# A change to a kernel

A Trainium2 kernel in raw Bass. Each change is traced through the code before it is run; then its result is given, and at the end why.

## The inputs

From the reference program:

~~~python
kernel_name = 'mk_xattn_ffn_d4_seqx_r8_8cd1f0'
~~~

The reference program's inputs, by name, type and shape:

~~~text
x: float32 [16, 128, 256]
ctx_2048: float32 [16, 128, 256]
L0_xattn_encoding: float32 [2, 1, 1, 256, 8]
L0_xattn_Wq: float32 [128, 128]
L0_xattn_bq: float32 [128]
L0_xattn_Wk: float32 [128, 128]
L0_xattn_bk: float32 [128]
L0_xattn_Wv: float32 [128, 128]
L0_xattn_bv: float32 [128]
L0_xattn_Wm: float32 [128, 128]
L0_xattn_bm: float32 [128]
L0_ffn_w_fc: float32 [1024, 256]
L0_ffn_w_proj: float32 [256, 1024]
L1_ffn_gate_w: float32 [32, 256]
L1_ffn_w_gate_up: float32 [32, 256, 352]
L1_ffn_w_down: float32 [32, 176, 256]
L1_ffn_ws_gate_up: float32 [256, 704]
L1_ffn_ws_down: float32 [352, 256]
L2_xattn_Wq: float32 [256, 256]
L2_xattn_Wk: float32 [64, 256]
L2_xattn_Wv: float32 [64, 256]
L2_xattn_Wfc: float32 [256, 256]
L2_xattn_bfc: float32 [256]
L2_ffn_gate_w: float32 [8, 256]
L2_ffn_gate_b: float32 [8]
L2_ffn_W1: float32 [8, 128, 256]
L2_ffn_W2: float32 [8, 256, 128]
L2_ffn_W3: float32 [8, 128, 256]
L2_ffn_Ws1: float32 [128, 256]
L2_ffn_Ws2: float32 [256, 128]
L2_ffn_Ws3: float32 [128, 256]
L3_xattn_ln_w: float32 [256]
L3_xattn_ln_b: float32 [256]
L3_xattn_wq: float32 [2048, 256]
L3_xattn_wq_scale: float32 []
L3_xattn_q_in_scale: float32 [256]
L3_xattn_wqx: float32 [2048, 256]
L3_xattn_wqx_scale: float32 []
L3_xattn_qx_in_scale: float32 [256]
L3_xattn_wk: float32 [1024, 256]
L3_xattn_wk_scale: float32 []
L3_xattn_k_in_scale: float32 [256]
L3_xattn_wv: float32 [1024, 256]
L3_xattn_wv_scale: float32 []
L3_xattn_v_in_scale: float32 [256]
L3_xattn_w_kv_x: float32 [2048, 256]
L3_xattn_qln_w: float32 [128]
L3_xattn_qln_b: float32 [128]
L3_xattn_kln_w: float32 [128]
L3_xattn_kln_b: float32 [128]
L3_xattn_qxln_w: float32 [128]
L3_xattn_qxln_b: float32 [128]
L3_xattn_kxln_w: float32 [128]
L3_xattn_kxln_b: float32 [128]
L3_xattn_wproj: float32 [256, 4096]
L3_xattn_proj_w_scale: float32 []
L3_xattn_proj_in_scale: float32 []
L3_xattn_proj_smooth: float32 [4096]
L3_ffn_wg: float32 [32, 256]
L3_ffn_w1: float32 [32, 256, 96]
L3_ffn_v1: float32 [32, 256, 96]
L3_ffn_w2: float32 [32, 96, 256]
~~~

## The kernel

This version passes the check below. Parts that the changes do not touch are left out, as marked.

~~~python
from contextlib import ExitStack
import numpy as np
import concourse.bass as bass
from concourse import mybir
F32 = mybir.dt.float32
BF16 = mybir.dt.bfloat16
I32 = mybir.dt.int32
F32R = mybir.dt.float32r
ALU = mybir.AluOpType
ACT = mybir.ActivationFunctionType
AX = mybir.AxisListType
RMAX = bass.bass_isa.ReduceOp.absmax
B, S, D = 16, 128, 256
P = 128
T = B * S
# ... lines 16 to 27 left out
                def _(sp):
                    for s in self.sems:
                        sp.sem_clear(s)
        self.ctx.close()
    def sb(self, name, shape, dt=F32):
        return self.ctx.enter_context(self.nc.sbuf_tensor(f"{self.name}_{name}", shape, dt))
    def ps(self, name, shape, dt=F32):
        return self.ctx.enter_context(self.nc.psum_tensor(f"{self.name}_{name}", shape, dt))
    def sem(self, name):
        s = self.ctx.enter_context(self.nc.semaphore(f"{self.name}_{name}"))
        self.sems.append(s)
        return s
def wait(engine, sem, value):
    if isinstance(value, int) and value <= 0:
        return
    engine.wait_ge(sem, value)
def at_batch(b, k, c):
    if isinstance(b, int):
        return k * b + c
    i, q = b
    return i * (2 * k) + (k * q + c)
def index(b):
    if isinstance(b, int):
        return b
    i, q = b
    return i * 2 + q
def parity(b):
    return b % 2 if isinstance(b, int) else b[1] % 2
def cols(tile, b):
    if isinstance(b, int):
        return tile[:, b, :]
    return tile[:, bass.ds(index(b), 1), :].rearrange("p a n -> p (a n)")
def col(tile, b):
    if isinstance(b, int):
        return tile[:, b:b + 1]
    return tile[:, bass.ds(index(b), 1)]
def row_stats(nc, X, mean, rstd, name, n=D, loads=(), loads_in=None, twice=False):
# ... lines 65 to 75 left out
            def _(sp):
                for dst, src in loads:
                    sp.dma_start(dst, src).then_inc(loads_in, 16)
# ... lines 79 to 96 left out
            def _(pool):
                nc.gpsimd.memset(half[:, :], -0.5).then_inc(half_ready, 1)
                pool.wait_ge(half_ready, 1)
                pool.wait_ge(var_ready, 1)
                nc.gpsimd.tensor_tensor(rstd[:, :], var[:, :], half[:, :], ALU.pow)
QUERY_PARTS = [0, 1, 2, 0, 1, 0]
KEY_PARTS = [0, 0, 0, 1, 1, 2]
PARTS = 3
I16 = mybir.dt.int16
class Attention:
    WAVES_HELD = 6
    def __init__(self, nc, st, X, name, heads, width, n, halves, scale, lead, stacks, values):
        self.nc, self.st, self.X, self.name = nc, st, X, name
        self.HEADS, self.HD, self.N, self.C = heads, width, n, n // P
# ... lines 111 to 115 left out
        self.W = heads * self.C * n // 1024
        self.QUADS = self.W // 2
        self.scale = scale
# ... lines 119 to 123 left out
        N, C, G = self.N, self.C, self.G
        sb, sem = st.sb, st.sem
# ... lines 126 to 131 left out
        self.ident = sb("ident", [P, P])
# ... lines 133 to 143 left out
        self.on = sb("on", [P, 2, D])
        self.mean = sb("mean", [P, B])
        self.rstd = sb("rstd", [P, B])
# ... lines 147 to 159 left out
        self.high_ready = sem("high_ready")
# ... lines 161 to 168 left out
        self.turned = sem("turned")
# ... lines 170 to 183 left out
        self.added = sem("added")
# ... lines 185 to 263 left out
        columns = part if N == P else slice((k % 2) * 256, (k % 2) * 256 + 256)
# ... lines 265 to 289 left out
        rows = slice(0, 8 * self.TQ)
# ... lines 291 to 363 left out
        rows = 32 * self.G
# ... lines 365 to 385 left out
        rows = (8 if self.HALVES == 2 else PARTS) * self.TQ
# ... lines 387 to 404 left out
        rows = 4 * self.G
# ... lines 406 to 419 left out
def stage_l0_attention(nc, dram, X):
    with Stage(nc, "a0") as st:
        a = Attention(nc, st, X, "a0", heads=16, width=8, n=256, halves=2, scale=1.0 / float(np.sqrt(8.0)), lead=32,
                      stacks=3, values=4)
        W, LEAD, DONE = a.W, a.LEAD, a.DONE
        xn = st.sb("xn", [P, 2, D])
        turn = st.sb("turn", [P, 2, 2, 2, D])
        r = st.sb("r", [P, 2, 2, D])
        parts = st.sb("parts", [P, 2, PARTS, 2, D], BF16)
# ... lines 429 to 440 left out
        summed = st.sem("summed")
# ... lines 442 to 625 left out
def stage_l1_attention(nc, dram, X):
    with Stage(nc, "a1") as st:
        a = Attention(nc, st, X, "a1", heads=8, width=16, n=256, halves=1, scale=0.25, lead=16, stacks=4, values=5)
        W, LEAD, DONE = a.W, a.LEAD, a.DONE
        xn = st.sb("xn", [P, 2, D])
        rest = st.sb("rest", [P, 2, 2, D])
        parts = st.sb("parts", [P, 2, 2, PARTS, 2, D], BF16)
# ... lines 633 to 745 left out
def stage_l2_attention(nc, dram, X):
    with Stage(nc, "a2") as st:
        a = Attention(nc, st, X, "a2", heads=32, width=8, n=128, halves=2, scale=1.0 / float(np.sqrt(8.0)), lead=18,
                      stacks=4, values=5)
        W, LEAD, DONE = a.W, a.LEAD, a.DONE
        xn = st.sb("xn", [P, 2, D])
        xt = st.sb("xt", [P, 2, 2, P])
        r = st.sb("r", [P, 3, D])
        parts = st.sb("parts", [P, 2, PARTS, 3, D], BF16)
# ... lines 755 to 923 left out
def normalised_transposed(nc, dram, X, xnt, ident, gate, name, loads=(), loads_in=None, stats=None):
    with Stage(nc, name) as st:
        mean, rstd = stats or (st.sb("mean", [P, B]), st.sb("rstd", [P, B]))
        xs = st.sb("xs", [P, 2, 4, D])
# ... lines 928 to 930 left out
        turned = st.sem("turned")
# ... lines 932 to 934 left out
            def _(sp):
                sp.dma_start(ident[:, :], dram["ident"]).then_inc(ident_in, 16)
                tile, source, gate_in = gate
                sp.dma_start(tile[:, :, :], source).then_inc(gate_in, 16)
# ... lines 939 to 941 left out
            def _(dve):
                for b in range(B // 4):
                    wait(dve, turned, b - 1)
                    for u in range(4):
                        k = b * 4 + u
                        nc.vector.tensor_scalar(xs[:, b % 2, u, :], X[:, k, :], mean[:, k:k + 1], rstd[:, k:k + 1],
                                                ALU.subtract, ALU.mult).then_inc(rows_ready, 1)
# ... lines 949 to 960 left out
            def _(act):
                for b in range(B // 4):
                    act.wait_ge(turned, b + 1)
                    nc.scalar.copy(xnt[:, :, b * 512:b * 512 + 512], tp[:, b % 2, :, :]).then_inc(taken, 1)
def router_logits(nc, xnt, gate, n_experts, logits, name):
    with Stage(nc, name) as st:
        gw, _, gate_in = gate
# ... lines 968 to 971 left out
            def _(pe):
                pe.wait_ge(gate_in, 16)
                for b in range(B):
                    for c in range(2):
                        last = nc.tensor.matmul(lp[:, b, :], xnt[:, c, b * P:b * P + P], gw[:, c, :],
                                                start=(c == 0), stop=(c == 1))
                last.then_inc(logits_done, 1)
            @block.vector
            def _(dve):
                dve.wait_ge(logits_done, 1)
                nc.vector.tensor_copy(logits[:, :, :], lp[:, :, :])
# ... lines 983 to 989 left out
    runs = [st.sb(name + "_run0", [P, B, n]), st.sb(name + "_run1", [P, B, n])]
# ... lines 991 to 999 left out
    src, step, turn = equal, 1, 0
# ... lines 1001 to 1005 left out
        src, step, turn = dst, 2 * step, 1 - turn
# ... lines 1007 to 1032 left out
def share_of_experts(nc, share, n_experts, ident, sharet, name):
    E = n_experts
    with Stage(nc, name) as st:
        first = st.sb("first", [P, B, E], BF16)
        second = st.sb("second", [P, B, E], BF16)
        rest = st.sb("rest", [P, B, E])
        parts = st.sb("parts", [P, B, P])
# ... lines 1040 to 1042 left out
        turned = st.sem("turned")
        with nc.Block() as block:
            @block.gpsimd
            def _(pool):
                nc.gpsimd.memset(parts[:, :, :], 0.0).then_inc(cleared, 1)
# ... lines 1048 to 1064 left out
            def _(pe):
                pe.wait_ge(parts_ready, 1)
                for b in range(B):
                    last = nc.tensor.transpose(tp[:, b * P:b * P + P], parts[:, b, :], ident[:, :])
                last.then_inc(turned, 1)
# ... lines 1070 to 1072 left out
        self.nc, self.tiles = nc, tiles
# ... lines 1074 to 1078 left out
        self.owner = st.sb("owner", [P, tiles, P], BF16) if owner else None
        self.x_high = st.sb("x_high", [P, 2, 2, 512], F32R)
        self.x_low = st.sb("x_low", [P, 2, 2, 512], F32R)
        self.w_in = st.sem("w_in")
# ... lines 1083 to 1091 left out
            silu = st.sb("silu", [P, 2, 512])
            gated = st.sb("gated", [P, 2, 512])
# ... lines 1094 to 1097 left out
            y_ps = st.ps("y_ps", [P, 4, 512])
# ... lines 1099 to 1107 left out
            silu_ready = st.sem("silu_ready")
            gated_ready = st.sem("gated_ready")
            hidden_ready = st.sem("hidden_ready")
            down_done = st.sem("down_done")
            added = st.sem("added")
# ... lines 1113 to 1116 left out
                def _(sp):
                    for t in range(R, L):
                        sp.wait_ge(w_low_ready, t - R + 1)
                        sp.dma_start(self.raw[:, t % R, :, :, :], self.w13[:, t, :, :, :]).then_inc(raw_in[t % R], 16)
# ... lines 1121 to 1164 left out
                    def down(tb, t):
                        pe.wait_ge(hidden_ready, tb * L + t + 1)
                        if t == 0:
                            wait(pe, added, tb)
                        for k in range(4):
                            last = nc.tensor.matmul(y_ps[:, k, 0:D], hidden[:, t % 2, k * P:k * P + P],
                                                    self.w2[:, t, :], start=(t == 0), stop=(t == L - 1))
                        last.then_inc(down_done, 1)
# ... lines 1173 to 1182 left out
                def _(act):
                    nc.scalar.copy(self.x_high[:, 0, :, :], xnt[:, :, rows(0)]).then_inc(x_high_ready, 1)
                    for tb in range(4):
                        for t in range(L):
                            act.wait_ge(gate_done, tb * L + t + 1)
                            wait(act, gated_ready, tb * L + max(t - 1, 0))
                            nc.scalar.activation(silu[:, t % 2, :], g_ps[:, :], ACT.Silu).then_inc(silu_ready, 1)
# ... lines 1190 to 1216 left out
def stage_l2_experts(nc, dram, X):
    E = 8
# ... lines 1219 to 1222 left out
        ident = st.sb("ident", [P, P])
# ... lines 1224 to 1237 left out
                def _(sp):
                    sp.dma_start(gb[:, :], dram["f2_gate_b"]).then_inc(gb_in, 16)
                @block.scalar
                def _(act):
                    on_act(act)
# ... lines 1243 to 1254 left out
def stage_l3_experts(nc, dram, X):
    E, K, F = 32, 8, 96
    with Stage(nc, "f3") as st:
# ... lines 1258 to 1260 left out
        ident = st.sb("ident", [P, P])
# ... lines 1262 to 1273 left out
                def _(act):
                    on_act(act)
# ... lines 1276 to 1300 left out
def stage_l0_ffn(nc, dram, X):
    HID = 4 * D
    OC = HID // P
    with Stage(nc, "f0") as st:
        mean, rstd = st.sb("mean", [P, B]), st.sb("rstd", [P, B])
# ... lines 1306 to 1312 left out
        scale = st.sb("scale", [P, 4])
        unscale = st.sb("unscale", [P, 4])
        out_scale = st.sb("out_scale", [P, 2])
        ident = st.sb("ident", [P, P])
        w_in = st.sem("w_in")
        row_stats(nc, X, mean, rstd, "f0s", loads=[(wfc[:, :], dram["f0_wfc"]), (wproj[:, :], dram["f0_wproj"]),
                                                   (ident[:, :], dram["ident"])], loads_in=w_in)
        with Stage(nc, "f0q") as qt:
# ... lines 1321 to 1331 left out
            turned = qt.sem("turned")
# ... lines 1333 to 1335 left out
                def _(pool):
                    pool.wait_ge(peak_ready, 1)
                    nc.gpsimd.partition_all_reduce(peak_all[:, 0:3], peak[:, 0:3], P, RMAX).then_inc(peak_known, 1)
# ... lines 1339 to 1388 left out
        with Stage(nc, "f0h") as ht:
# ... lines 1390 to 1394 left out
            with Stage(nc, "f0u") as ut:
# ... lines 1396 to 1398 left out
                with nc.Block() as block:
# ... lines 1400 to 1416 left out
                    def _(act):
                        with act.Fori(0, OC // 2) as i:
                            for u in range(2):
                                act.wait_ge(h_done, i * 2 + (u + 1))
                                nc.scalar.activation(hid[:, bass.ds(i * 2 + u, 1), :].rearrange("p a n -> p (a n)"),
                                                     h_ps[:, u, :], ACT.Relu, scale=out_scale[:, 0:1]).then_inc(h_taken, 1)
                    @block.vector
                    def _(dve):
                        with dve.Fori(0, OC) as i:
                            dve.wait_ge(h_taken, i + 1)
                            nc.vector.tensor_reduce(peaks[:, bass.ds(i, 1)], hid[:, bass.ds(i, 1), :], AX.XY, ALU.max)
            PAIRS = B // 2
            with Stage(nc, "f0d") as dt:
                y_ps = dt.ps("y_ps", [P, 2, 2, 512])
# ... lines 1431 to 1436 left out
                y_done = dt.sem("y_done")
                y_added = dt.sem("y_added")
                with nc.Block() as block:
                    @block.gpsimd
                    def _(pool):
                        pool.wait_ge(peak_ready, 1)
                        nc.gpsimd.partition_all_reduce(peak_all[:, 3:4], peak[:, 3:4], P, RMAX).then_inc(peak_known, 1)
                    @block.vector
                    def _(dve):
# ... lines 1446 to 1454 left out
                        def quantise(b):
# ... lines 1456 to 1463 left out
                            wait(dve, y_done, at_batch(b, 1, -1))
                            nc.vector.tensor_tensor(hid8[:, parity(b), :, :], h, m, ALU.subtract).then_inc(hid_ready, 1)
                            nc.vector.drain()
                        def add(b):
                            dve.wait_ge(y_done, at_batch(b, 1, 1))
# ... lines 1469 to 1483 left out
                    def _(act):
                        act.wait_ge(unscale_ready, 1)
                        def square(b):
# ... lines 1487 to 1490 left out
                            nc.scalar.activation(scaled[:, parity(b), :, :], h, ACT.Identity,
                                                 scale=unscale[:, 3:4]).then_inc(squared, 1)
# ... lines 1493 to 1495 left out
                    def _(pe):
                        def product(b):
# ... lines 1498 to 1504 left out
                            last.then_inc(y_done, 1)
# ... lines 1506 to 1510 left out
def lay_out_experts(v, a):
# ... lines 1512 to 1515 left out
        tiles = -(-units // P)
# ... lines 1517 to 1537 left out
    a["f3_w"] = packed(flat_units(v["L3_ffn_w1"]), flat_units(v["L3_ffn_v1"]), v["L3_ffn_w2"].reshape(-1, D))
    a["f3_owner"] = owners(32, 96)
    a["f1_gate"] = chunked(v["L1_ffn_gate_w"].T)
    gu = v["L1_ffn_w_gate_up"].reshape(32, 2, P, 352).transpose(2, 0, 1, 3).reshape(P, 32, 704)
    down = np.zeros((P, 32, 2, D), np.float32)
    down[:88] = v["L1_ffn_w_down"].reshape(32, 2, 88, D).transpose(2, 0, 1, 3)
    a["f1_w"] = np.concatenate([gu, down.reshape(P, 32, 512)], 2)
# ... lines 1545 to 1547 left out
    a["f1_before"] = (token[:, None] < token[None, :]).astype(np.float32)
    a["f1_ones"] = np.ones((P, P), np.float32)
    a["f1_places"] = np.broadcast_to(np.arange(1, CAPACITY + 1, dtype=np.float32), (P, CAPACITY))
    place = np.full((P, 1), -1.0, np.float32)
    owner = np.zeros((P, 16, P), np.float32)
    for u in range(2):
        place[64 * u:64 * u + CAPACITY, 0] = np.arange(1, CAPACITY + 1)
# ... lines 1555 to 1566 stand in the diff
        mean, rstd = st.sb("mean", [P, B]), st.sb("rstd", [P, B])
        place1 = st.sb("place1", [P, B, E])
# ... lines 1569 to 1576 stand in the diff
        with Stage(nc, "f1r") as rt:
            logits = rt.sb("logits", [P, B, E])
            probs = rt.sb("probs", [P, B, E])
            chosen = rt.sb("chosen", [P, B, E])
            group_top = rt.sb("group_top", [P, B, G])
            keep = rt.sb("keep", [P, B, G])
            before = rt.sb("before", [P, P])
            ones = rt.sb("ones", [P, P])
            totals = [rt.sb("totals0", [P, B, E]), rt.sb("totals1", [P, B, E])]
            valid = rt.sb("valid", [P, B, E])
            earlier = rt.ps("earlier", [P, B, E])
            sums = rt.ps("sums", [P, B, E])
            turned = rt.ps("turned", [E, T])
# ... lines 1590 to 1595 left out
            router_logits(nc, xnt, gate, E, logits, "f1g")
            with nc.Block() as block:
                on_act, on_dve = softmax_rows(nc, block, logits, probs, E, rt, "sm")
                @block.sync
# ... lines 1600 to 1605 stand in the diff
                @block.scalar
                def _(act):
                    on_act(act)
                @block.vector
                def _(dve):
# ... lines 1611 to 1615 left out
                    v.tensor_tensor(grouped, grouped, keep[:, :, :].unsqueeze(3).broadcast_to([P, B, G, E // G]),
# ... lines 1617 to 1625 left out
                    src, step, turn = totals[0], 1, 1
                    while step < B:
# ... lines 1628 to 1631 left out
                        src, step, turn = dst, 2 * step, 1 - turn
# ... lines 1633 to 1637 left out
                    v.scalar_tensor_tensor(place1[:, :, :], place1[:, :, :], 1.0, valid[:, :, :], ALU.add, ALU.mult)
                    v.scalar_tensor_tensor(weight[:, :, :], probs[:, :, :], SCALE, valid[:, :, :],
# ... lines 1640 to 1643 left out
                    v.tensor_copy(placet[0:E, :], turned[:, :])
                @block.tensor
                def _(pe):
# ... lines 1647 to 1650 left out
                                     start=True, stop=True)
                    nc.tensor.matmul(sums[:, :, :].rearrange("p b e -> p (b e)"), ones[:, :], flat,
                                     start=True, stop=True).then_inc(counted, 1)
                    pe.wait_ge(places_ready, 1)
# ... lines 1655 to 1831 stand in the diff
                with nc.Block() as block:
                    @block.sync
                    def _(sp):
                        sp.dma_start(owner[:, :, :].bitcast(I16), dram["f1_owner"]).then_inc(const_in, 16)
                        sp.dma_start(place[:, :], dram["f1_place"]).then_inc(const_in, 16)
# ... lines 1837 to 1884 stand in the diff
    v = nc.vector
    v.tensor_scalar(v16, v16, -FP8_MAX, FP8_MAX, ALU.max, ALU.min)
    v.drain()
    v.tensor_scalar(exponent.bitcast(I16), v16.bitcast(I16), EXPONENT_BITS >> 16, None, ALU.bitwise_and)
    v.drain()
    return v.tensor_scalar(magic, exponent, 2.0 ** -6, 1.5 * 2.0 ** 4, ALU.max, ALU.mult)
class Layer3Matrices:
    TILES = 8
    def __init__(self, nc, st):
# ... lines 1894 to 1901 left out
        self.high_ready = st.sem("high_ready")
        self.low_ready = st.sem("low_ready")
    def tile(self, t):
# ... lines 1905 to 1908 left out
        scale = None if variant is None else self.in_scale[:, variant, c:c + 1]
        return name, c, n, w[:, 0, c, n:n + 1024], w[:, 1, c, n:n + 1024], scale
    def sp_load(self, sp, dram, t):
        name, c, n, high, low, scale = self.tile(t)
        wait(sp, self.low_ready, t - 1)
        sp.dma_start(self.wraw[:, t % 2, :], dram[name][:, c, n:n + 1024]).then_inc(self.wraw_in[t % 2], 16)
    def act_high(self, act, t):
        name, c, n, high, low, scale = self.tile(t)
        act.wait_ge(self.wraw_in[t % 2], 16 * (t // 2 + 1))
        if scale is None:
            self.nc.scalar.copy(high, self.wraw[:, t % 2, :]).then_inc(self.high_ready, 1)
        else:
            self.nc.scalar.activation(high, self.wraw[:, t % 2, :], ACT.Identity, scale=scale).then_inc(self.high_ready, 1)
    def dve_low(self, dve, t):
        name, c, n, high, low, scale = self.tile(t)
        dve.wait_ge(self.high_ready, t + 1)
        if scale is None:
            self.nc.vector.tensor_tensor(low, self.wraw[:, t % 2, :], high.bitcast(F32),
                                         ALU.subtract).then_inc(self.low_ready, 1)
        else:
            self.nc.vector.scalar_tensor_tensor(low, self.wraw[:, t % 2, :], scale, high.bitcast(F32),
                                                ALU.mult, ALU.subtract).then_inc(self.low_ready, 1)
    def ready(self, engine, own, n):
        engine.wait_ge(self.low_ready, n if own else self.TILES + n)
class Layer3Pass:
# ... lines 1934 to 1980 left out
        self.nc, self.dram, self.X, self.mats, self.mean, self.rstd, self.own = nc, dram, X, matrices, mean, rstd, own
        self.name = name
    def run(self):
        nc, dram = self.nc, self.dram
# ... lines 1985 to 1988 left out
        with Stage(nc, self.name) as st:
            sb, ps, sem = st.sb, st.ps, st.sem
# ... lines 1991 to 1995 left out
            ident = sb("ident", [P, P])
            minus_half = sb("minus_half", [P, 24])
            if own:
# ... lines 1999 to 2001 left out
                xs = sb("xs", [P, D])
# ... lines 2003 to 2029 left out
            t_ps = ps("t_ps", [P, 2, 4, P])
# ... lines 2031 to 2043 left out
            xs_ready = sem("xs_ready")
# ... lines 2045 to 2066 left out
            added = sem("added")
# ... lines 2068 to 2076 left out
            def steps(engine, tasks, cut_weights=None, cut_output=None):
                def step(a, c, p, r):
                    batch = {"a": a, "c": c, "p": p, "r": r}
# ... lines 2080 to 2098 left out
            with nc.Block() as block:
# ... lines 2100 to 2165 left out
                def _(pe):
# ... lines 2167 to 2172 left out
                    def product(out, b, k, w, columns):
# ... lines 2174 to 2180 left out
                        for i, (lhs, rhs) in enumerate(pairs):
                            mm = nc.tensor.matmul(out, lhs, rhs, start=(i == 0), stop=(i == len(pairs) - 1))
# ... lines 2183 to 2432 left out
        mean, rstd = st.sb("mean", [P, B]), st.sb("rstd", [P, B])
# ... lines 2434 to 2436 left out
            def _(sp):
                sp.dma_start(mats.in_scale[:, :, :], dram["a3_in_scale"]).then_inc(mats.scale_in, 16)
                for t in range(2):
                    mats.sp_load(sp, dram, t)
# ... lines 2441 to 2461 left out
    one = np.ones((P, 8), np.float32)
# ... lines 2463 to 2480 left out
    ident = np.eye(P, dtype=f)
# ... lines 2482 to 2495 left out
    for k, rows in (("q", token), ("k", np.arange(P))):
# ... lines 2497 to 2521 left out
def network(nc, dram, out, stages=STAGES):
    with ExitStack() as ctx:
        X = ctx.enter_context(nc.sbuf_tensor("X", [P, B, D], F32))
# ... lines 2525 to 2528 left out
            def _(sp):
                sp.dma_start(X[:, :, :], dram["x"]).then_inc(x_in, 16)
                sp.wait_ge(x_in, 16)
# ... lines 2532 to 2535 left out
            def _(sp):
                for j in range(4):
                    for k in range(2):
                        first = 16 * (4 * k + j)
                        sp.dma_start(out.rearrange("b p n -> p b n")[first:first + 16],
                                     X[2 * j + k:P:8, :, :]).then_inc(x_out, 16)
                sp.wait_ge(x_out, 8 * 16)
def build(nc, arrays, stages=STAGES):
    dram = {k: nc.dram_tensor(f"in_{k}", a.shape, I16 if a.dtype == np.int16 else F32, kind="ExternalInput").ap() for k, a in arrays.items()}
# ... lines 2545 to 2554 left out
~~~

## The check

Each version is built for the chip and then run in the instruction-level simulator with its race detector on. The run must end, and the outputs must be finite and agree with the reference within bounds. A version can fail by a data race, a semaphore race, a deadlock, NaN or inf, wrong values, a read of memory that it has not written, or a refusal by the build. The simulator fills memory that was never written with NaN and refuses most reads of bytes that still belong to an earlier tile. The race detector takes semaphore waits and drains, with what follows from them, as order. Queue order serves between TensorE's matmuls and transposes, except in the row-tile case below; on another engine it does not order a compute instruction's write after an earlier compute instruction's read, whatever the distance. It also counts as data races, when nothing orders them, two engines on one PSUM bank and 32-partition quadrant, reads included; two matmuls from different row tiles of one tiling mode into one bank and quadrant; and two Pool instructions in which different Q7 cores both read or both write the same 16 partitions, the cores being counted from each operand's start partition. A wait on an engine's compute instruction covers its earlier compute instructions. Most reads of SBUF or PSUM bytes last written under another tensor's name are refused, padding included.

## Change 1, to the kernel above

~~~diff
--- before.py
+++ after.py
@@ -1555,12 +1555,16 @@
         for q in range(16):
             owner[2 * q + u:PARTS * 32:32, q, 64 * u:64 * u + CAPACITY] = 1.0
     a["f1_place"], a["f1_owner"] = place, bf16_bits(owner)
+    same = np.zeros((4, 4, 8, 8, CAPACITY), np.float32)
+    same[:, 0] = np.eye(8, dtype=np.float32)[None, :, :, None]
+    a["f1_same"] = same.reshape(P, 8 * CAPACITY)
 CAPACITY = 48
 def stage_l1_experts(nc, dram, X):
     E, G, KG, K, C = 32, 8, 3, 6, CAPACITY
     SCALE = 16.0
     F = 88
     Q = E // 2
+    SLOTS = 6
     W = 704 + 2 * D
     with Stage(nc, "f1") as st:
         xnt = st.sb("xnt", [P, 2, T])
@@ -1569,8 +1573,10 @@
         weight = st.sb("weight", [P, B, E])
         ident = st.sb("ident", [P, P])
         placet = st.sb("placet", [P, T], BF16)
-        weightt = st.sb("weightt", [P, T], BF16)
         experts = GatedExperts(nc, st, dram, "f1_shared", 3, None)
+        w = st.sb("w", [P, SLOTS, 2, W])
+        w_in = [st.sem(f"w_in{k}") for k in range(SLOTS)]
+        source = dram["f1_w"].rearrange("p (q u) n -> p q u n", u=2)
         gate = (st.sb("gw", [P, 2, E]), dram["f1_gate"], st.sem("gate_in"))
         normalised_transposed(nc, dram, X, xnt, ident, gate, "f1n", loads=experts.loads, loads_in=experts.w_in,
                               stats=(mean, rstd))
@@ -1600,6 +1606,8 @@
                 def _(sp):
                     for dst, src in ((before, "f1_before"), (ones, "f1_ones")):
                         sp.dma_start(dst[:, :], dram[src]).then_inc(const_in, 16)
+                    for q in range(SLOTS):
+                        sp.dma_start(w[:, q, :, :], source[:, q, :, :]).then_inc(w_in[q], 16)
                 @block.gpsimd
                 def _(pool):
                     nc.gpsimd.memset(placet[:, :], 0.0).then_inc(cleared, 1)
@@ -1655,177 +1663,202 @@
                     for b in range(B):
                         last = nc.tensor.transpose(turned[:, b * P:b * P + P], place1[:, b, :], ident[:, :])
                     last.then_inc(turned_done, 1)
-        share_of_experts(nc, weight, E, ident, weightt, "f1t")
         with Stage(nc, "f1x") as xt:
-            xbt = xt.sb("xbt", [P, 2, E * C])
-            results = xt.sb("results", [P, Q, D])
+            xbt = xt.sb("xbt", [P, 2, E * C + 64 - C])
+            slot_weight = xt.sb("slot_weight", [P, Q])
             with Stage(nc, "f1d") as dt:
-                xs = dt.sb("xs", [P, D])
-                rest = dt.sb("rest", [P, D])
-                parts = dt.sb("parts", [P, 2, PARTS, D], BF16)
-                hot = dt.sb("hot", [P, 2, E, C], BF16)
+                xs = dt.sb("xs", [P, 2, D])
+                parts = dt.sb("parts", [P, 2, 2, D], F32R)
+                hot = dt.sb("hot", [P, 2, E, C], F32R)
                 places = dt.sb("places", [P, C])
+                same = dt.sb("same", [P, 8 * C])
+                spread = dt.sb("spread", [P, 8 * C])
+                ones = dt.sb("ones", [P, 1])
+                wp = dt.sb("wp", [P, B, 4, 32])
                 x_ps = dt.ps("x_ps", [P, 2, E * C])
+                ws_ps = dt.ps("ws_ps", [P, 512])
+                slot_ps = dt.ps("slot_ps", [P, 512])
                 places_in = dt.sem("places_in")
+                zeroed = dt.sem("zeroed")
+                weight_ready = dt.sem("weight_ready")
+                xs_ready = dt.sem("xs_ready")
+                high_ready = dt.sem("high_ready")
                 hot_ready = dt.sem("hot_ready")
                 sent = dt.sem("sent")
+                spread_ready = dt.sem("spread_ready")
+                slots_done = dt.sem("slots_done")
+                by_group = weight[:, :, :].rearrange("p b (j e) -> p (b j) e", j=4)
+                wflat = wp[:, :, :, :].rearrange("p b j n -> p (b j) n")
                 with nc.Block() as block:
                     @block.sync
                     def _(sp):
                         sp.dma_start(places[:, :], dram["f1_places"]).then_inc(places_in, 16)
+                        sp.dma_start(same[:, :], dram["f1_same"]).then_inc(places_in, 16)
+                    @block.gpsimd
+                    def _(pool):
+                        nc.gpsimd.memset(wflat, 0.0).then_inc(zeroed, 1)
+                        nc.gpsimd.memset(ones[:, :], 1.0).then_inc(zeroed, 1)
+                        nc.gpsimd.memset(xbt[:, :, E * C:], 0.0).then_inc(zeroed, 1)
+                        nc.gpsimd.memset(slot_weight[:, :], 0.0).then_inc(zeroed, 1)
                     @block.vector
                     def _(dve):
-                        def batch(b):
-                            q = parity(b)
-                            wait(dve, sent, at_batch(b, 1, -1))
-                            nc.vector.tensor_scalar(xs[:, :], cols(X, b), col(mean, b), col(rstd, b),
-                                                    ALU.subtract, ALU.mult)
-                            nc.vector.drain()
-                            nc.vector.tensor_copy(parts[:, q, 0, :], xs[:, :])
-                            nc.vector.drain()
-                            nc.vector.tensor_tensor(rest[:, :], xs[:, :], parts[:, q, 0, :], ALU.subtract)
-                            nc.vector.drain()
-                            nc.vector.tensor_copy(parts[:, q, 1, :], rest[:, :])
-                            nc.vector.drain()
-                            nc.vector.tensor_tensor(parts[:, q, 2, :], rest[:, :], parts[:, q, 1, :], ALU.subtract)
-                            p1 = place1[:, b, :] if isinstance(b, int) else \
-                                place1[:, bass.ds(index(b), 1), :].rearrange("p a n -> p (a n)")
-                            nc.vector.tensor_tensor(hot[:, q, :, :], p1.unsqueeze(2).broadcast_to([P, E, C]),
-                                                    places[:, :].unsqueeze(1).broadcast_to([P, E, C]),
-                                                    ALU.is_equal).then_inc(hot_ready, 1)
-                        dve.wait_ge(places_in, 16)
-                        batch(0)
-                        batch(1)
-                        with dve.Fori(1, B // 2) as i:
-                            batch((i, 0))
-                            batch((i, 1))
+                        dve.wait_ge(places_in, 32)
+                        for b in range(B):
+                            wait(dve, high_ready, b - 1)
+                            nc.vector.tensor_scalar(xs[:, b % 2, :], X[:, b, :], mean[:, b:b + 1], rstd[:, b:b + 1],
+                                                    ALU.subtract, ALU.mult).then_inc(xs_ready, 1)
+                            wait(dve, sent, b - 1)
+                            nc.vector.tensor_tensor(hot[:, b % 2, :, :],
+                                                    place1[:, b, :].unsqueeze(2).broadcast_to([P, E, C]),
+                                                    places[:, :].unsqueeze(1).broadcast_to([P, E, C]), ALU.is_equal)
+                            dve.wait_ge(high_ready, b + 1)
+                            nc.vector.tensor_tensor(parts[:, b % 2, 1, :], xs[:, b % 2, :],
+                                                    parts[:, b % 2, 0, :].bitcast(F32), ALU.subtract
+                                                    ).then_inc(hot_ready, 1)
                         dve.wait_ge(sent, B)
-                        nc.vector.tensor_copy(xbt[:, 0, :], x_ps[:, 0, :])
+                        nc.vector.tensor_tensor(spread[:, :], ws_ps[:, 0:8 * C], same[:, :],
+                                                ALU.mult).then_inc(spread_ready, 1)
+                        nc.vector.tensor_copy(xbt[:, 0, 0:E * C], x_ps[:, 0, :])
+                        dve.wait_ge(slots_done, 1)
+                        dve.wait_ge(zeroed, 4)
+                        for u in range(2):
+                            rows = slice(64 * u, 64 * u + C)
+                            nc.vector.tensor_copy(slot_weight[rows, :], slot_ps[rows, 0:Q])
                     @block.tensor
                     def _(pe):
-                        def batch(b, first=False, last=False):
-                            q = parity(b)
-                            pe.wait_ge(hot_ready, at_batch(b, 1, 1))
-                            hotf = hot[:, q, :, :].rearrange("p e c -> p (e c)")
+                        for b in range(B):
+                            pe.wait_ge(hot_ready, b + 1)
+                            hotf = hot[:, b % 2, :, :].rearrange("p e c -> p (e c)")
                             for c in range(2):
                                 for k in range(E * C // 512):
-                                    for p in range(PARTS):
-                                        mm = nc.tensor.matmul(x_ps[:, c, k * 512:k * 512 + 512],
-                                                              parts[:, q, p, c * P:c * P + P],
-                                                              hotf[:, k * 512:k * 512 + 512],
-                                                              start=(first and p == 0), stop=(last and p == PARTS - 1))
+                                    for p in range(2):
+                                        nc.tensor.matmul(x_ps[:, c, k * 512:k * 512 + 512],
+                                                         parts[:, b % 2, p, c * P:c * P + P],
+                                                         hotf[:, k * 512:k * 512 + 512],
+                                                         start=(b == 0 and p == 0), stop=(b == B - 1 and p == 1))
+                            if b == 0:
+                                pe.wait_ge(weight_ready, 1)
+                            for j in range(4):
+                                mm = nc.tensor.matmul(ws_ps[32 * j:32 * j + 32, 0:8 * C], wp[:, b, j, :],
+                                                      hotf[:, 8 * C * j:8 * C * j + 8 * C].bitcast(F32),
+                                                      start=(b == 0), stop=(b == B - 1))
                             mm.then_inc(sent, 1)
-                        batch(0, first=True)
-                        batch(1)
-                        with pe.Fori(1, B // 2 - 1) as i:
-                            batch((i, 0))
-                            batch((i, 1))
-                        batch(B - 2)
-                        batch(B - 1, last=True)
+                        pe.wait_ge(spread_ready, 1)
+                        pe.wait_ge(zeroed, 2)
+                        for e in range(E):
+                            q, u, rows, k = e // 2, e % 2, slice(32 * (e // 8), 32 * (e // 8) + 32), e % 8
+                            mm = nc.tensor.matmul(slot_ps[64 * u:64 * u + C, q:q + 1], spread[rows, k * C:k * C + C],
+                                                  ones[rows, :], start=True, stop=True)
+                        mm.then_inc(slots_done, 1)
                     @block.scalar
                     def _(act):
+                        for b in range(B):
+                            if b == 1:
+                                act.wait_ge(zeroed, 1)
+                                nc.scalar.copy(wflat[:, :, 0:8], by_group).then_inc(weight_ready, 1)
+                            act.wait_ge(xs_ready, b + 1)
+                            wait(act, sent, b - 1)
+                            nc.scalar.copy(parts[:, b % 2, 0, :], xs[:, b % 2, :]).then_inc(high_ready, 1)
                         act.wait_ge(sent, B)
-                        nc.scalar.copy(xbt[:, 1, :], x_ps[:, 1, :])
-            SLOTS = 4
+                        nc.scalar.copy(xbt[:, 1, 0:E * C], x_ps[:, 1, :])
+            results = xt.sb("results", [P, Q, 2, D], F32R)
             with Stage(nc, "f1w") as wt:
-                w = wt.sb("w", [P, SLOTS, 2, W])
-                silu = wt.sb("silu", [P, 2, 2, 2, C])
-                gated = wt.sb("gated", [P, 2, 2, 2, 64])
+                silu = wt.sb("silu", [P, 2, 2 * F])
+                gated = wt.sb("gated", [P, 2, 2 * F])
+                gatedt = wt.sb("gatedt", [P, 2, 2, P])
                 gu_ps = wt.ps("gu_ps", [P, 2, 512])
+                t_ps = wt.ps("t_ps", [P, 2, 512])
                 y_ps = wt.ps("y_ps", [P, 2, 512])
-                w_in = [wt.sem(f"w_in{s}") for s in range(SLOTS)]
-                gated_zero = wt.sem("gated_zero")
                 gu_done = wt.sem("gu_done")
                 silu_ready = wt.sem("silu_ready")
                 gated_ready = wt.sem("gated_ready")
+                turned = wt.sem("turned")
+                gatedt_ready = wt.sem("gatedt_ready")
                 y_done = wt.sem("y_done")
+                high_taken = wt.sem("high_taken")
                 y_taken = wt.sem("y_taken")
-                def gu_view(s):
-                    return gu_ps[0:F, s, 0:8 * C].rearrange("p (u m h c) -> p u m h c", u=2, m=2, h=2)
+                def t_view(q):
+                    return t_ps[0:F, q % 2, 0:2 * P].rearrange("p (h n) -> p h n", h=2)
                 with nc.Block() as block:
                     @block.sync
                     def _(sp):
-                        source = dram["f1_w"].rearrange("p (q u) n -> p q u n", u=2)
-                        for s in range(SLOTS):
-                            sp.dma_start(w[:, s, :, :], source[:, s, :, :]).then_inc(w_in[s], 16)
-                        with sp.Fori(1, Q // SLOTS) as i:
-                            for s in range(SLOTS):
-                                sp.wait_ge(y_done, i * SLOTS + (s + 1 - SLOTS))
-                                sp.dma_start(w[:, s, :, :], source[:, bass.ds(i * SLOTS + s, 1), :, :].rearrange(
-                                    "p a u n -> p (a u) n")).then_inc(w_in[s], 16)
-                    @block.gpsimd
-                    def _(pool):
-                        nc.gpsimd.memset(gated[:, :, :, :, :], 0.0).then_inc(gated_zero, 1)
-                    def twos(engine, body):
-                        with engine.Fori(0, Q // SLOTS) as i:
-                            for first in range(0, SLOTS, 2):
-                                body(i, first)
+                        for q in range(SLOTS, Q):
+                            sp.wait_ge(y_done, q - SLOTS + 1)
+                            sp.dma_start(w[:, q % SLOTS, :, :], source[:, q, :, :]).then_inc(w_in[q % SLOTS], 16)
                     @block.tensor
                     def _(pe):
-                        def body(i, first):
-                            for s in range(2):
-                                k = first + s
-                                pe.wait_ge(w_in[k], i * 16 + 16)
-                                pe.wait_ge(gated_ready, i * SLOTS + first)
+                        def gate_up(q):
+                            pe.wait_ge(w_in[q % SLOTS], 16 * (q // SLOTS + 1))
+                            wait(pe, gated_ready, q - 1)
+                            for c in range(2):
                                 for u in range(2):
-                                    rows = (i * SLOTS + k) * 2 + u
-                                    for m in range(4):
-                                        for c in range(2):
-                                            mm = nc.tensor.matmul(
-                                                gu_ps[0:F, s, (u * 4 + m) * C:(u * 4 + m + 1) * C],
-                                                w[:, k, u, c * 352 + m * F:c * 352 + (m + 1) * F],
-                                                xbt[:, c, bass.ds(rows * C, C)], start=(c == 0), stop=(c == 1))
-                                mm.then_inc(gu_done, 1)
-                            for s in range(2):
-                                k = first + s
-                                pe.wait_ge(gated_ready, i * SLOTS + (k + 1))
-                                pe.wait_ge(y_taken, i * SLOTS + first)
+                                    first = (2 * q + u) * C
+                                    mm = nc.tensor.matmul(gu_ps[64 * u:64 * u + 64, q % 2, 0:4 * F],
+                                                          xbt[:, c, first:first + 64],
+                                                          w[:, q % SLOTS, u, c * 4 * F:c * 4 * F + 4 * F],
+                                                          start=(c == 0), stop=(c == 1))
+                            mm.then_inc(gu_done, 1)
+                        def turn(q):
+                            pe.wait_ge(gated_ready, q + 1)
+                            wait(pe, gatedt_ready, q - 1)
+                            for h in range(2):
+                                mm = nc.tensor.transpose(t_view(q)[:, h, :], gated[:, q % 2, h * F:h * F + F], ident[:, :])
+                            mm.then_inc(turned, 1)
+                        def down(q):
+                            pe.wait_ge(gatedt_ready, q + 1)
+                            wait(pe, y_taken, q - 1)
+                            for h in range(2):
                                 for u in range(2):
-                                    for h in range(2):
-                                        mm = nc.tensor.matmul(y_ps[64 * u:64 * u + 64, s, 0:D], gated[0:F, s, u, h, :],
-                                                              w[0:F, k, u, 704 + h * D:704 + (h + 1) * D],
-                                                              start=(h == 0), stop=(h == 1))
-                                mm.then_inc(y_done, 1)
-                        twos(pe, body)
+                                    mm = nc.tensor.matmul(y_ps[64 * u:64 * u + 64, q % 2, 0:D],
+                                                          gatedt[0:F, q % 2, h, 64 * u:64 * u + 64],
+                                                          w[0:F, q % SLOTS, u, 704 + h * D:704 + h * D + D],
+                                                          start=(h == 0), stop=(h == 1))
+                            mm.then_inc(y_done, 1)
+                        for q in range(Q + 2):
+                            if q < Q:
+                                gate_up(q)
+                            if 0 < q <= Q:
+                                turn(q - 1)
+                            if q > 1:
+                                down(q - 2)
                     @block.scalar
                     def _(act):
-                        def body(i, first):
-                            for s in range(2):
-                                act.wait_ge(gu_done, i * SLOTS + (first + s + 1))
-                                act.wait_ge(gated_ready, i * SLOTS + first)
-                                for u in range(2):
-                                    mm = nc.scalar.activation(silu[0:F, s, u, :, :], gu_view(s)[:, u, 0, :, :], ACT.Silu)
-                                mm.then_inc(silu_ready, 1)
-                        twos(act, body)
+                        for q in range(Q + 2):
+                            if q < Q:
+                                act.wait_ge(gu_done, q + 1)
+                                wait(act, gated_ready, q - 1)
+                                nc.scalar.activation(silu[:, q % 2, :], gu_ps[:, q % 2, 0:2 * F],
+                                                     ACT.Silu).then_inc(silu_ready, 1)
+                            if 0 < q <= Q:
+                                act.wait_ge(turned, q)
+                                wait(act, y_done, q - 2)
+                                nc.scalar.copy(gatedt[0:F, (q - 1) % 2, :, :], t_view(q - 1)).then_inc(gatedt_ready, 1)
+                            if q > 1:
+                                act.wait_ge(y_done, q - 1)
+                                nc.scalar.activation(results[:, q - 2, 0, :], y_ps[:, q % 2, 0:D], ACT.Identity,
+                                                     scale=slot_weight[:, q - 2:q - 1]).then_inc(high_taken, 1)
                     @block.vector
                     def _(dve):
-                        def body(i, first):
-                            for s in range(2):
-                                dve.wait_ge(silu_ready, i * SLOTS + (first + s + 1))
-                                dve.wait_ge(y_done, i * SLOTS + first)
-                                for u in range(2):
-                                    mm = nc.vector.tensor_tensor(gated[0:F, s, u, :, 0:C], silu[0:F, s, u, :, :],
-                                                                 gu_view(s)[:, u, 1, :, :], ALU.mult)
-                                mm.then_inc(gated_ready, 1)
-                            for s in range(2):
-                                k = first + s
-                                dve.wait_ge(y_done, i * SLOTS + (k + 1))
-                                nc.vector.tensor_copy(
-                                    results[:, bass.ds(i * SLOTS + k, 1), :].rearrange("p a n -> p (a n)"),
-                                    y_ps[:, s, 0:D]).then_inc(y_taken, 1)
-                        dve.wait_ge(gated_zero, 1)
-                        twos(dve, body)
+                        for q in range(Q + 2):
+                            if q < Q:
+                                dve.wait_ge(silu_ready, q + 1)
+                                wait(dve, turned, q - 1)
+                                nc.vector.tensor_tensor(gated[:, q % 2, :], silu[:, q % 2, :],
+                                                        gu_ps[:, q % 2, 2 * F:4 * F], ALU.mult).then_inc(gated_ready, 1)
+                            if q > 1:
+                                dve.wait_ge(high_taken, q - 1)
+                                nc.vector.scalar_tensor_tensor(results[:, q - 2, 1, :], y_ps[:, q % 2, 0:D],
+                                                               slot_weight[:, q - 2:q - 1],
+                                                               results[:, q - 2, 0, :].bitcast(F32),
+                                                               ALU.mult, ALU.subtract).then_inc(y_taken, 1)
             with Stage(nc, "f1c") as ct:
                 owner = ct.sb("owner", [P, Q, P], BF16)
                 place = ct.sb("place", [P, 1])
-                wrep = ct.sb("wrep", [P, 2, 512])
-                back = ct.sb("back", [P, 2, 512])
+                back = ct.sb("back", [P, 2, 512], F32R)
                 pos_ps = ct.ps("pos_ps", [P, 2, 512])
-                w_ps = ct.ps("w_ps", [P, 2, 512])
                 out_ps = ct.ps("out_ps", [P, 4, 512])
                 const_in = ct.sem("const_in")
                 spread_done = ct.sem("spread_done")
-                wrep_ready = ct.sem("wrep_ready")
                 back_ready = ct.sem("back_ready")
                 summed = ct.sem("summed")
                 added = ct.sem("added")
@@ -1837,48 +1870,42 @@
                     @block.tensor
                     def _(pe):
                         pe.wait_ge(const_in, 32)
-                        with pe.Fori(0, 4) as tb:
-                            def spread(q):
-                                pe.wait_ge(back_ready, tb * Q + max(q - 1, 0))
-                                nc.tensor.matmul(pos_ps[:, q % 2, :], owner[:, q, :], placet[:, bass.ds(tb * 512, 512)],
-                                                 start=True, stop=True)
-                                nc.tensor.matmul(w_ps[:, q % 2, :], owner[:, q, :], weightt[:, bass.ds(tb * 512, 512)],
-                                                 start=True, stop=True).then_inc(spread_done, 1)
-                            def collect(q):
-                                pe.wait_ge(back_ready, tb * Q + (q + 1))
+                        def spread(n):
+                            tb, q = divmod(n, Q)
+                            wait(pe, back_ready, n - 1)
+                            nc.tensor.matmul(pos_ps[:, q % 2, :], owner[:, q, :], placet[:, tb * 512:tb * 512 + 512],
+                                             start=True, stop=True).then_inc(spread_done, 1)
+                        def collect(n):
+                            tb, q = divmod(n, Q)
+                            pe.wait_ge(back_ready, n + 1)
+                            for t in range(4):
                                 if q == 0:
-                                    pe.wait_ge(added, tb)
-                                for t in range(4):
-                                    mm = nc.tensor.matmul(out_ps[:, t, 0:D], back[:, q % 2, t * P:t * P + P],
-                                                          results[:, q, :], start=(q == 0), stop=(q == Q - 1))
-                                mm.then_inc(summed, 1)
-                            spread(0)
-                            for q in range(Q):
-                                if q + 1 < Q:
-                                    spread(q + 1)
-                                collect(q)
-                    @block.scalar
-                    def _(act):
-                        with act.Fori(0, 4) as tb:
-                            for q in range(Q):
-                                act.wait_ge(spread_done, tb * Q + (q + 1))
-                                act.wait_ge(back_ready, tb * Q + max(q - 1, 0))
-                                nc.scalar.copy(wrep[:, q % 2, :], w_ps[:, q % 2, :]).then_inc(wrep_ready, 1)
+                                    wait(pe, added, 4 * (tb - 1) + t + 1)
+                                mm = nc.tensor.matmul(out_ps[:, t, :], back[:, q % 2, t * P:t * P + P],
+                                                      results[:, q, :, :].rearrange("p k n -> p (k n)"),
+                                                      start=(q == 0), stop=(q == Q - 1))
+                            mm.then_inc(summed, 1)
+                        spread(0)
+                        for n in range(4 * Q):
+                            if n + 1 < 4 * Q:
+                                spread(n + 1)
+                            collect(n)
                     @block.vector
                     def _(dve):
                         dve.wait_ge(const_in, 32)
-                        with dve.Fori(0, 4) as tb:
-                            for q in range(Q):
-                                dve.wait_ge(wrep_ready, tb * Q + (q + 1))
-                                dve.wait_ge(summed, tb * Q + max(q - 1, 0))
-                                nc.vector.scalar_tensor_tensor(back[:, q % 2, :], pos_ps[:, q % 2, :], place[:, 0:1],
-                                                               wrep[:, q % 2, :], ALU.is_equal,
-                                                               ALU.mult).then_inc(back_ready, 1)
-                            dve.wait_ge(summed, tb * Q + Q)
-                            for t in range(4):
-                                x = X[:, bass.ds(tb * 4 + t, 1), :].rearrange("p a n -> p (a n)")
-                                mm = nc.vector.tensor_tensor(x, x, out_ps[:, t, 0:D], ALU.add)
-                            mm.then_inc(added, 1)
+                        for n in range(4 * Q):
+                            tb, q = divmod(n, Q)
+                            dve.wait_ge(spread_done, n + 1)
+                            wait(dve, summed, n - 1)
+                            nc.vector.tensor_scalar(back[:, q % 2, :], pos_ps[:, q % 2, :], place[:, 0:1], None,
+                                                    ALU.is_equal).then_inc(back_ready, 1)
+                            if q == Q - 1:
+                                dve.wait_ge(summed, n + 1)
+                                for t in range(4):
+                                    x = X[:, tb * 4 + t, :]
+                                    nc.vector.tensor_tensor(x, x, out_ps[:, t, 0:D], ALU.add)
+                                    nc.vector.drain()
+                                    nc.vector.tensor_tensor(x, x, out_ps[:, t, D:2 * D], ALU.add).then_inc(added, 1)
         experts.run(X, xnt, None, "f1e")
 HEAD = 128
 def round_fp8_magic16(nc, v16, exponent, magic):
~~~

### Trace

1. Hunks in diff order.
- Host: adds `f1_same`, shape [128, 384]; adds `SLOTS = 6`.
- Stage f1: drops `weightt`; adds `w` [P,6,2,1216] and six `w_in`.
- f1r: SP issues six loads of `w`. `share_of_experts` is dropped.
- f1d: `parts` and `hot` become F32R; `same`, `spread`, `ones`, `wp`, `ws_ps` and `slot_ps` are new, with seven new semaphores. `xbt` gains 16 columns and `slot_weight` [P,16] is new.
- f1w: gate/up has tokens on partitions, a transpose and a down product follow, and `results` becomes an F32R high/low pair.
- f1c: the weight replica is gone, loops are unrolled, and output is 512 wide.

2. Do the sizes fit? In f1d, `x_ps` is 2*1536*4 = 12288 B, six banks. `ws_ps` and `slot_ps` take one each, eight in all. f1w holds 2+2+2 banks and f1c holds 2+4. In SBUF, `w` is 58368 B, `results` 32768, `xbt` 12416, `X` and `xnt` 16384 each. Some of the `GatedExperts` tensors are in left-out lines, so a total cannot be formed; the printed ones stay well below the limit.

3. Weight loads: slot q has its own semaphore at 16. For q=6, SP waits `y_done >= 1`, so `down(0)` has finished, and `gate_up(0)` stands ahead of it on PE. `gate_up(6)` waits `w_in[0] >= 32`. For q=15, `y_done >= 10` covers `down(9)`, the last user of slot 3. One DMA per slot is in flight, so counts do not mix.

4. f1d pipeline, b=0: DVE writes `xs` slot 0, `xs_ready` 1; ACT copies to high, `high_ready` 1; DVE writes low, `hot_ready` 1; PE multiplies, then waits `weight_ready`. Could that hang? ACT reaches the weight copy at b=1 before it waits for anything of b=1, and needs only `zeroed >= 1`. No cycle. At b=2 DVE waits `high_ready >= 1` and `sent >= 1`, and ACT waits `sent >= 1`, so parts and hot of slot 0 are free. At b=15 the waits are 14, and 16 after high. Fine.

5. Can DVE's write of `xs` at b=2 overtake its own read in the low subtraction of b=0? Queue order alone does not serve. ACT's high copy of b=1 waited `xs_ready >= 2`, a DVE instruction issued after that subtraction, and DVE waited `high_ready >= 2` in b=1. The chain covers the read.

6. Are the spread values right? `same[:, 0]` sets partition 32j+r, columns k*48.., to one where r == k. `wp[:, b, j, 0:8]` holds experts 8j..8j+7, and the other 24 columns are zero by Pool's memset. So `spread[32j+k, k*48+c]` is expert 8j+k's weight in slot c, and the rest is zero. `ws_ps` matmuls take K=128, M=32: one row tile, four column tiles, each `start` clearing only its own quadrant. That bank is sound.

7. Next the slot products:
`nc.tensor.matmul(slot_ps[64 * u:64 * u + C, q:q + 1], spread[rows, k * C:k * C + C], ones[rows, :], start=True, stop=True)` with `rows = slice(32 * (e // 8), ...)`.
K is 32 and M is 48. The Trainium skill's TensorE page says the row tile follows the operands' start partition and the column tile the output's. Values:
- e=6: rows 0..31, u=0, output partitions 0..47, column 3.
- e=7: rows 0..31, u=1, output partitions 64..111, column 3.
- e=8: rows 32..63, u=0, output partitions 0..47, column 4.
- e=16 and e=24: rows from 64 and from 96, partitions 0..47 again.
All land in the one bank of `slot_ps`.

8. Does anything order e=6 before e=8? The waits `spread_ready >= 1` and `zeroed >= 2` precede the loop, and only e=31 increments `slots_done`. Between the two stands only e=7, another matmul. Both have the same shape, hence the same tiling mode, and differ in row tile, 0 against 1. Both write quadrants 0 and 1 of the bank. Do disjoint columns save them? The Trainium skill's PSUM page says different row tiles may not access one bank at the same time, that software must order them, and that two such writes in one bank and quadrant raise a collision. The check excepts row tiles from queue order and names this pair as a data race. The same pair recurs at e=7/9, 14/16 and 22/24. This one does not close.

9. The rest of f1d: DVE reads `ws_ps` after `sent >= 16`. DVE then reads banks 0-2 and ACT banks 3-5. `slot_weight` rows are overwritten after `zeroed >= 4`; rows 48..63 and 112..127 stay zero. `xbt` columns 1536..1551 come from Pool's third memset, so `first + 64` = 1552 for expert 31 stays inside and written.

10. f1w: `gate_up(2)` waits `gated_ready >= 1`, after both ACT and DVE have read bank 0. DVE reads the bank only after `silu_ready`. `turn` and `down` have the same pattern through `gatedt_ready`, `high_taken` and `y_taken`. `down` takes K=88 at partition 0 for both u: one row tile. M=64 fills all 128 partitions of `y_ps`. At the last trip q=17, `down(15)` waits `y_taken >= 14`, given at DVE's q=15. No hang.

11. f1c: `spread(n)` waits `back_ready >= n-1`, and `back` is rewritten after `summed >= n-1`. At tb=1, t=0 PE waits `added >= 1`, given after both adds on that bank; a drain sits between the adds to `X`. Closed.

12. Forecast: the hand-offs close by their semaphores, and the layouts give correct sums. The fault is the slot products of step 8, whose row tiles change within one bank and quadrant with nothing between. It holds on every schedule, since no semaphore is involved, and f1d comes before the other rewritten stages. The race detector should report a data race on `slot_ps`.

Verdict before the run: it fails with a data race (chance of passing: 7 in 100).

### Result

The version failed with a data race.

~~~text
PsumBankConflict: PSUM bank conflict (core 0): PE WRITE(f1d_slot_ps) and the earlier PE WRITE(f1d_slot_ps) both use PSUM bank 7, partitions 0-31, and nothing orders them: the earlier instruction is PE instruction #3074 and engine PE is only synchronized with PE instructions through #3067. PSUM collision: two Tensor Engine matmuls from different row tiles (stationary operands at SBUF partitions 0 and 32, tiling mode 32x64) write the same PSUM bank quadrant (partitions 0-47 and 0-47) without ordering. The PE array runs different row tiles of one tiling mode concurrently; on trn2 this is NRT error 1004 (PSUM_COLLISION) at 4 or more fp32 columns per matmul and silently wrong sums at 1-2 columns.
Prior Instruction I-8550 :  PE Matmult out=[dt.float32@f1d_slot_ps_set+3:[[512, 48], [1, 1]]] in=[dt.float32@f1d_ones_set:[[1, 32], [1, 1]], dt.float32@f1d_spread_set+288:[[384, 32], [1, 48]]] start_tensor_calc=True stop_tensor_calc=True tile_size=(32, 64) tile_position=(0, 0) 
Current Instruction I-8552 :  PE Matmult out=[dt.float32@f1d_slot_ps_set+4:[[512, 48], [1, 1]]] in=[dt.float32@f1d_ones_set+32:[[1, 32], [1, 1]], dt.float32@f1d_spread_set+12288:[[384, 32], [1, 48]]] start_tensor_calc=True stop_tensor_calc=True tile_size=(32, 64) tile_position=(32, 0) 
~~~

## Trying a fix

Steps 7 and 8 found this fault. I-8550 is e=6 (`set+3`, `spread_set+288`, tile position (0, 0)) and I-8552 is e=8 (`set+4`, tile position (32, 0)); both write bank 7, partitions 0-47. A repair must wait for completion at each row-tile change.

~~~diff
--- before.py
+++ after.py
@@ -1720,5 +1720,5 @@
                                                 ALU.mult).then_inc(spread_ready, 1)
                         nc.vector.tensor_copy(xbt[:, 0, 0:E * C], x_ps[:, 0, :])
-                        dve.wait_ge(slots_done, 1)
+                        dve.wait_ge(slots_done, 4)
                         dve.wait_ge(zeroed, 4)
                         for u in range(2):
@@ -1748,7 +1748,10 @@
                         for e in range(E):
                             q, u, rows, k = e // 2, e % 2, slice(32 * (e // 8), 32 * (e // 8) + 32), e % 8
+                            if k == 0:
+                                wait(pe, slots_done, e // 8)
                             mm = nc.tensor.matmul(slot_ps[64 * u:64 * u + C, q:q + 1], spread[rows, k * C:k * C + C],
                                                   ones[rows, :], start=True, stop=True)
-                        mm.then_inc(slots_done, 1)
+                            if k == 7:
+                                mm.then_inc(slots_done, 1)
                     @block.scalar
                     def _(act):
~~~

The products at e=7, 15, 23 and 31 each add one to `slots_done`. PE waits for 1, 2 and 3 before e=8, 16 and 24, so all products of the earlier row tile have completed. DVE now needs 4, the full count, and every increment precedes the wait it serves, so no hang arises. The remaining risk is a fault in f1w, f1c or the values that this collision hid; the printed hand-offs there appear closed. Chance of passing: 84 in 100.

The patched version passed the check.

The run confirms that three PE waits on `slots_done`, with a DVE wait for 4, order the row tiles; it was a simulator run, and the patched version was not run on a chip. This cures the fault. The waits also order e=7 before e=8, and likewise 15/16 and 23/24. Those pairs write different quadrants, so the check does not ask for an order between them; the guide that the PSUM page of the Trainium skill quotes words the rule for the whole bank. "A repair must wait for completion at each row-tile change" is too strong: keeping all the products on one row tile would also do.

## Why change 1 failed

Queue order serves between TensorE's matmuls and transposes, except between two matmuls from different row tiles of one tiling mode that write one bank and quadrant. The rule is on the PSUM page of the Trainium skill: different row tiles may not access one bank at the same time, and software has to order them. Disjoint columns do not help. Before the change f1d had no slot products, and its matmuls contracted over all 128 partitions, on one row tile.

A chip could be harmed too: each slot product writes one column, where the page and the message give silently wrong sums.

The trace in hindsight. The forecast was right. Step 8 decided it, on the operands laid out in step 7. The recurrences at 7/9, 14/16 and 22/24 are real, but the list is short: 15/17 and 23/25 change row tile on output partitions 64 to 111 in the same way.

One small count in step 1 is false: "seven new semaphores". The f1d hunk adds six: `zeroed`, `weight_ready`, `xs_ready`, `high_ready`, `spread_ready` and `slots_done`.

Step 2 formed no SBUF total because lines are left out. The patched version passed with the f1w and f1c lines and the f1d batch loops unchanged, so the check objects to none of the hand-offs in steps 3 to 5, 10 and 11. No second fault showed.

To carry over. When a change slices a matmul's contraction rows at different 32-partition starts, list row tile, output quadrants and bank for successive matmuls, and look for a wait or a drain between any two from different row tiles of one tiling mode that write one bank and quadrant, even if the columns are disjoint and other matmuls stand between them.
